# A change to a kernel

A Trainium2 kernel in raw Bass. Each change is traced through the code before it is run; then its result is given, and at the end why.

## The inputs

From the reference program:

~~~python
kernel_name = 'mk_adaln_attn_ffn_d1_seqx_r8_9083c5'
~~~

The reference program's inputs, by name, type and shape:

~~~text
x: float32 [64, 32, 128]
cond_1024: float32 [64, 128]
mask_Bx1x1xS_ff0: float32 [64, 1, 1, 32]
L0_cond_c_attn_w: float32 [128, 384]
L0_cond_c_attn_b: float32 [384]
L0_cond_c_proj_w: float32 [128, 128]
L0_cond_c_proj_b: float32 [128]
L0_cond_uk_w: float32 [128, 128]
L0_cond_uk_b: float32 [128]
L0_cond_uv_w: float32 [128, 128]
L0_cond_uv_b: float32 [128]
L0_attn_q_proj_w: float32 [128, 128]
L0_attn_k_proj_w: float32 [128, 128]
L0_attn_v_proj_w: float32 [128, 128]
L0_attn_b_proj_w: float32 [4, 128]
L0_attn_q_conv_w: float32 [128, 4]
L0_attn_k_conv_w: float32 [128, 4]
L0_attn_v_conv_w: float32 [128, 4]
L0_attn_fir_short_w: float32 [4, 32, 7]
L0_attn_fir_long_w: float32 [4, 32, 31]
L0_attn_alpha: float32 [4, 1]
L0_attn_gmix_w1: float32 [256, 128]
L0_attn_gmix_b1: float32 [256]
L0_attn_gmix_w2: float32 [16, 256]
L0_attn_gmix_b2: float32 [16]
L0_attn_o_norm_w: float32 [32]
L0_attn_o_proj_w: float32 [128, 128]
L0_cond2_WQ_w: float32 [128, 1024]
L0_cond2_WQ_b: float32 [1024]
L0_cond2_WK_w: float32 [128, 1024]
L0_cond2_WK_b: float32 [1024]
L0_cond2_WV_w: float32 [128, 1024]
L0_cond2_WV_b: float32 [1024]
L0_cond2_WO_w: float32 [1024, 128]
L0_cond2_WO_b: float32 [128]
L0_ffn_router_w: float32 [8, 128]
L0_ffn_router_b: float32 [8]
L0_ffn_fc1_w: float32 [8, 512, 128]
L0_ffn_fc1_b: float32 [8, 512]
L0_ffn_fc2_w: float32 [8, 128, 512]
L0_ffn_fc2_b: float32 [8, 128]
L0_ffn_layer_scale: float32 [8, 128]
~~~

## The kernel

This version passes the check below. Parts that the changes do not touch are left out, as marked.

~~~python
import numpy as np
import concourse.bass as bass
from concourse import mybir
from contextlib import ExitStack
NB, L, D = 64, 32, 128
N = NB * L
P = 128
T = N // P
J = P // L
CH = 4
NC = N // CH
H1, D1 = 16, 8
G1 = 4
K1 = L + 1
H2, D2 = 4, 32
# ... lines 16 to 22 left out
TH, NH = T // 2, N // 2
# ... lines 24 to 47 left out
def program(nc, xT, w, cst, mask, fc1, fc2, xscr, yscr, nscr, vscr, uscr, zscr, out):
    fp32, i32 = mybir.dt.float32, mybir.dt.int32
    ALU, ACT, AX = mybir.AluOpType, mybir.ActivationFunctionType, mybir.AxisListType
# ... lines 51 to 53 left out
    with ctx:
        def sb(name, cols, parts=P, dt=fp32):
            return ctx.enter_context(nc.sbuf_tensor(name, [parts, cols], dt))
        def sem(name):
            return ctx.enter_context(nc.semaphore(name))
        W = sb("W", WW)
        Cn = sb("Cn", CW)
        XT = sb("XT", N)
        hT = sb("hT", N)
        Z2 = sb("Z2", T * P, 64)
        kimg = sb("kimg", NB)
# ... lines 65 to 67 left out
        SM = sb("SM", 2464)
        AR = sb("AR", AREA)
        PS = ctx.enter_context(nc.psum_tensor("PS", [P, 8, 512], fp32))
        def wt(name, a=0, b=None):
            o, n = wo[name]
            return W[:, o + a:o + (n if b is None else b)]
        def cs(name, a=0, b=None):
            o, n = co[name]
            return Cn[:, o + a:o + (n if b is None else b)]
# ... lines 77 to 84 left out
        def br(at, n):
            return AR[:, AREA_A + at:AREA_A + at + n]
        def bank(i, cols=512, at=0):
            return PS[:, i, at:at + cols]
        Qd = ar(0, 4096).rearrange("p (g n) -> p g n", g=G1)
        K0 = ar(4096, 1056).rearrange("p (g t k) -> p g t k", g=G1, t=TH)
# ... lines 91 to 108 left out
        pre = [br(1120 * i, 1120).rearrange("p (b l) -> p b l", b=NB // 2) for i in range(3)]
        qkv = [br(3360 + NH * i, NH) for i in range(3)]
        qkv3 = [x.rearrange("p (b l) -> p b l", b=NB // 2) for x in qkv]
        sqr = [br(0, NH), br(NH, NH)]
        g1T = br(0, 2 * NH).rearrange("p (m n) -> p m n", m=2)
        fl = br(2240, NH).rearrange("p (b l) -> p b l", b=NB // 2)
        O = br(3360, NH).rearrange("p (t h c) -> p t h c", t=TH, h=H2)
        OS = br(4384, NH).rearrange("p (t h c) -> p t h c", t=TH, h=H2)
        OT = br(5408, NH)
        VB = br(6432, NH).rearrange("p (h t c) -> p h t c", h=H2, t=TH)
# ... lines 119 to 125 stand in the diff
        UT = br(12576, NH).rearrange("p (h t c) -> p h t c", h=H2, t=TH)
        GA = br(13600, 2048).rearrange("p (h t n) -> p h t n", h=H2, t=TH)
        BR = br(15648, 4096).rearrange("p (t r h c) -> p t r h c", t=TH, r=4, h=H2)
        beta, nk, nq, cf1, cf2 = (small(TH * H2).rearrange("p (h t) -> p h t", h=H2) for _ in range(5))
        gate, mu, sd, bmx = (small(TH * 16).rearrange("p (t r h) -> p t r h", t=TH, r=4) for _ in range(4))
# ... lines 131 to 170 left out
        s_x = [sem(f"x{c}_in") for c in range(CH)]
        s_img, s_imgsb = sem("img_ps"), sem("img_sb")
        s_qp, s_kp, s_qsw, s_ksw = sem("q_ps"), sem("k_ps"), sem("q_swz"), sem("k_swz")
        s_zero, s_k00 = sem("zeroed"), sem("k_img_slot")
        s_vie, s_z1p, s_z1 = sem("vie"), sem("z1_ps"), sem("z1_sb")
        s_ak, s_ak3, s_z2p, s_z2s, s_z2d, s_z2 = sem("ak_ps"), sem("ak_sb"), sem("z2_ps"), sem("z2_sb"), sem("z2_dram"), sem("z2_in")
        s_mk = sem("mask_sum")
        a_kx, a_s, a_s1, a_mx, a_s3, a_p, a_pn, a_xr = (sem(f"a_{n}") for n in ("kx", "s", "s1", "mx", "s3", "p", "pn", "xr"))
        a_pie, a_t, a_pt, a_v, a_vt, a_vx, a_pv, a_at, a_h, a_hs = (
            sem(f"a_{n}") for n in ("pie", "t", "pt", "v", "vt", "vx", "pv", "at", "h", "hs"))
# ... lines 181 to 189 stand in the diff
             "q qs k ks kx t ts s s1 mx s3 p pn ptc pie ptd pit pits pv at y ys yt ytm lg zero").split())
# ... lines 191 to 194 left out
        d_ga = [sem(f"d_ga{c}") for c in range(CH)]
        block = ctx.enter_context(nc.Block())
        USES = []
        for half in range(2):
# ... lines 199 to 202 left out
        def use(half, name, n=0):
            i = USES.index((half, name, n))
            return 6 + i % 2, b_full[i % 2], b_free[i % 2], i // 2 + 1
        def await_full(eng, *u):
            b, full, _, n = use(*u)
            eng.wait_ge(full, n)
            return b
        def await_freed(eng, *u):
            _, _, free, n = use(*u)
            eng.wait_ge(free, n)
        def freed(ins, *u):
            ins.then_inc(use(*u)[2], 1)
# ... lines 215 to 275 left out
        def _(pool):
            mv = mask.rearrange("(t j) k -> j t k", j=J)
            pool.memset(Mk[:, :, :], 0.0).then_inc(s_mk, 1)
            pool.memset(Qd, 0.0).then_inc(s_zero, 1)
            pool.wait_ge(s_mk, 1)
            for j in range(J):
                pool.dma_start(Mk[32 * j:32 * j + 32, :, 1:K1], mv[j:j + 1].broadcast_to([32, T, L])).then_inc(s_am, 16)
            pool.wait_ge(s_c, 16)
            pool.wait_ge(s_imgsb, 2)
            pool.tensor_tensor(vie, vimg[:, :].rearrange("p (b o) -> p b o", o=1).broadcast_to([P, NB, H1]),
                               cs("hm16").rearrange("p (o h) -> p o h", o=1).broadcast_to([P, NB, H1]), ALU.mult).then_inc(s_vie, 1)
            pool.wait_ge(s_am, 16 * J)
# ... lines 288 to 296 stand in the diff
                                   hm4, ALU.mult).then_inc(a_kx, 1)
            def repeat(t):
                pool.wait_ge(s_x[t // 4], 16)
                if t >= 1:
                    pool.wait_ge(a_v, t)
                pool.tensor_copy(Xr, XT[:, t * P:(t + 1) * P].rearrange("p (j o n) -> p j o n", j=J, o=1).broadcast_to([P, J, 4, L])).then_inc(a_xr, 1)
            def shift(t):
                pool.wait_ge(a_mx, t + 1)
                pool.tensor_tensor(S2[:, t % 2], S2[:, t % 2], mx1[:, t % 2].rearrange("p (h o) -> p h o", o=1).broadcast_to([P, H1, K1]),
                                   ALU.subtract).then_inc(a_s3, 1)
# ... lines 307 to 312 left out
            def tile1(t):
                if t < T:
                    expand(t)
                    repeat(t)
                if 1 <= t <= T:
                    values(t - 1)
                    shift(t - 1)
            def q_sum(half):
                for i in range(1, 4):
# ... lines 322 to 324 left out
                    pool.tensor_tensor(qkv3[0], qkv3[0], prod[i % 2], ALU.add).then_inc(b_qa, 1)
            def v_scaled(half):
                pool.wait_ge(b_coef, half + 1)
                for c in range(2):
                    await_freed(pool, half, f"vt{c}")
                if half:
                    pool.wait_ge(b_solved, 1)
                pool.tensor_tensor(VB, BR[:, :, 2].rearrange("p t h c -> p h t c"),
                                   cf1.rearrange("p h (t o) -> p h t o", o=1).broadcast_to([P, H2, TH, D2]), ALU.mult).then_inc(b_vb, 1)
            def couplings(half):
# ... lines 335 to 353 stand in the diff
                    v = BR[:, 4 * g:4 * g + 4, 0:1]
                    pool.tensor_tensor(v.rearrange("p t r h c -> p t (r h) c"), v.rearrange("p t r h c -> p t (r h) c"),
                                       gate[:, 4 * g:4 * g + 4, 0:1].rearrange("p t r (h o) -> p t (r h) o", o=1).broadcast_to([P, 4, H2, D2]), ALU.mult).then_inc(b_mixp, 1)
            def zero3():
                pool.wait_ge(a_h, T)
                pool.wait_ge(a_s, T)
                pool.memset(kx3, 0.0).then_inc(c_zero, 1)
                pool.memset(Zt, 0.0).then_inc(d_zt, 1)
            def shift3(t):
                pool.wait_ge(c_mx, t + 1)
                pool.tensor_tensor(Sc, Sc, mx3.rearrange("p (h o) -> p h o", o=1).broadcast_to([P, H3, K3]), ALU.subtract).then_inc(c_s3, 1)
            def diag3(t):
# ... lines 366 to 368 left out
                pool.tensor_tensor(PTd, PTc.rearrange("p (h o q) -> p h o q", h=H3, o=1).broadcast_to([P, H3, 2, L]),
                                   cs("jm2").rearrange("p (o i u) -> p o i u", o=1, u=1).broadcast_to([P, H3, 2, L]), ALU.mult).then_inc(c_ptd, 1)
            def tile3(t):
                if t >= 1:
                    diag3(t - 1)
                if t < T:
# ... lines 375 to 381 stand in the diff
                    piece(0)
# ... lines 383 to 404 left out
                                            in_offset=bass.IndirectOffsetOnAxis(ap=gI[:, s * T + t:s * T + t + 1], axis=0)).then_inc(d_ga[t // 4], 16)
# ... lines 406 to 431 stand in the diff
                    pe.wait_ge(s_z1, t // 4 - 1)
                ins = mm(PS[0:64, 6 + (t // 4) % 2, (t % 4) * P:(t % 4 + 1) * P], vie[:, J * t:J * t + J, :], wt("cproj"), start=True, stop=True)
# ... lines 434 to 442 left out
            def image_output(r):
                pe.wait_ge(s_ak3, 2)
                if r:
                    pe.wait_ge(s_z2s, 1)
                for i in range(8):
                    h = 8 * r + i
                    o = 64 * (h % 2)
                    ins = mm(PS[0:64, 6 + (h % 2), (i // 2) * P:(i // 2 + 1) * P], av3[o:o + 64, (h // 2) * NB:(h // 2 + 1) * NB],
                             wt("wo3", (h // 2) * P, (h // 2 + 1) * P)[o:o + 64], start=True, stop=True)
# ... lines 452 to 459 stand in the diff
                             Kx[:, t % 2, g].rearrange("p h k -> p (h k)"), start=True, stop=True)
                ins.then_inc(a_s, 1)
            def v_rows(t):
                pe.wait_ge(a_xr, t + 1)
# ... lines 464 to 470 stand in the diff
                ins.then_inc(a_v, 1)
            def turn(t):
# ... lines 473 to 479 left out
                pe.transpose(PS[0:64, 4, 0:P], Pie1[:, t % 2].rearrange("p j h -> p (j h)"), ident).then_inc(a_t, 1)
# ... lines 481 to 490 left out
            def project(t):
                pe.wait_ge(a_at, t + 1)
                mm(PS[:, 4, P:2 * P], Z1[:, t, :], PiT1[0:64, t % 2], start=True, stop=False)
# ... lines 494 to 502 stand in the diff
                    weigh(t - 2)
                    project(t - 2)
                if 1 <= t <= T:
                    turn(t - 1)
# ... lines 507 to 511 left out
            def filled(ins, half, name, n=0):
# ... lines 513 to 519 stand in the diff
                        pe.wait_ge(a_hs, 4 * n + 4)
                        b = take(half, name, c)
                        filled(mm(bank(b), wt(name + "pT"), hT[:, n * NC:(n + 1) * NC], start=True, stop=True), half, name, c)
            def v_turn(half):
# ... lines 524 to 535 left out
            def norms(half):
# ... lines 537 to 542 left out
            def gram(half, name, lhs, rhs):
                for h in range(H2):
                    b = take(half, name, h)
                    for t in range(TH):
                        for f in range(2):
                            c0 = t * P + 64 * f
# ... lines 549 to 557 stand in the diff
                    m, c = n // 2, n % 2
                    b = take(half, "g1", n)
                    filled(mm(bank(b), wt("gw1T", m * P, (m + 1) * P), hT[:, (2 * half + c) * NC:(2 * half + c + 1) * NC], start=True, stop=True), half, "g1", n)
                for n in (2, 3):
                    await_freed(pe, half, "g1", n)
# ... lines 563 to 567 left out
            def filters_turn(half):
# ... lines 569 to 576 left out
            def read_out(half):
# ... lines 578 to 586 left out
            def out_proj(half):
                for c in range(2):
                    pe.wait_ge(b_on, 2 * half + c + 1)
# ... lines 590 to 593 left out
                for c in range(2):
                    await_freed(pe, half, "ot", c)
                    b = take(half, "op", c)
                    filled(mm(bank(b), wt("opT"), OT[:, c * NC:(c + 1) * NC], start=True, stop=True), half, "op", c)
# ... lines 598 to 605 stand in the diff
                    pe.wait_ge(c_ys, t)
                pe.transpose(PS[0:64, 4, 0:P], Pie3.rearrange("p j h -> p (j h)"), ident).then_inc(c_pit, 1)
# ... lines 608 to 640 left out
            def turn3(t):
                pe.wait_ge(c_ys, t + 1)
                pe.transpose(bank(5, P), YT, ident)
                mm(bank(5, E, P), YT, wt("rwT"), start=True, stop=True).then_inc(c_yt, 1)
            def tile3(t):
                if t < T:
                    if t % (T // CH) == 0:
                        await_freed(pe, t // TH, "op", t // 4 % 2)
# ... lines 649 to 660 stand in the diff
                    scores3(t)
                if t >= 1:
                    output3(t - 1)
                    turn3(t - 1)
            image_values()
            for t in range(TH):
                tile1(t)
# ... lines 668 to 684 stand in the diff
                tile3(t)
# ... lines 686 to 688 left out
            mm(bank(2, 2 * T * E), cs("ones"), ohf, start=True, stop=True).then_inc(d_cum, 1)
# ... lines 690 to 723 left out
        def _(act):
            A = act.activation
            act.wait_ge(s_w, 16)
# ... lines 727 to 741 stand in the diff
                if t >= 2:
                    act.wait_ge(a_pie, t - 1)
                A(P1[:, t % 2].rearrange("p h k -> p (h k)"), S2[:, t % 2].rearrange("p h k -> p (h k)"), ACT.Exp).then_inc(a_p, 1)
            def turned(t):
# ... lines 746 to 748 left out
                A(PT1[:, t % 2].rearrange("p g n -> p (g n)"), bank(2), ACT.Copy).then_inc(a_pt, 1)
                if t >= 2:
                    act.wait_ge(a_h, t - 1)
                A(PiT1[0:64, t % 2], PS[0:64, 4, 0:P], ACT.Copy).then_inc(a_pt, 1)
            def weighed(t):
                act.wait_ge(a_pv, t + 1)
                A(aT1[:, t % 2], bank(5, P), ACT.Copy).then_inc(a_at, 1)
            def projected(t):
# ... lines 757 to 764 stand in the diff
                    weighed(t - 2)
# ... lines 766 to 771 stand in the diff
                act.wait_ge(b_pad, half + 1)
                for i, name in ((2, "v"), (1, "k"), (0, "q")):
                    for c in range(2):
                        b = await_full(act, half, name, c)
                        out_of_bank(pre[i][:, 16 * c:16 * c + 16, 3:PADW], bank(b).rearrange("p (b l) -> p b l", l=L), half, name, c)
            def v_rows_out(half):
                act.wait_ge(b_cv, 2 * half + 1)
                A(qkv[2], qkv[2], ACT.Silu).then_inc(b_silu, 1)
                act.wait_ge(b_cv, 2 * half + 2)
# ... lines 781 to 787 left out
                for c in range(2):
                    b = await_full(act, half, f"vt{c}")
# ... lines 790 to 792 left out
                b = await_full(act, half, "beta")
                freed(A(beta, bank(b, TH * H2).rearrange("p (t h) -> p h t", h=H2), ACT.Sigmoid), half, "beta")
            def squares(half):
                act.wait_ge(b_silu, 3 * half + 3)
                A(sqr[1], qkv[1], ACT.Square).then_inc(b_sq, 1)
                A(sqr[0], qkv[0], ACT.Square).then_inc(b_sq, 1)
# ... lines 799 to 806 stand in the diff
                        A(prod[lag % 2][:, :, 0:L - lag], qkv3[2][:, :, 0:L - lag], ACT.Copy, scale=wt("firs", 6 - lag, 7 - lag)).then_inc(b_fm, 1)
                    else:
                        A(fs, qkv3[2], ACT.Copy, scale=wt("firs", 6, 7)).then_inc(b_fm, 1)
            def gelus(half):
                for n in range(4):
# ... lines 812 to 827 stand in the diff
                A(gate, gate, ACT.Exp).then_inc(b_exp, 1)
            def finish(half):
                act.wait_ge(b_mix, half + 1)
                A(OS, O, ACT.Square).then_inc(b_osq, 1)
                act.wait_ge(b_ors, 2 * half + 1)
                A(oms, oms, ACT.Sqrt).then_inc(b_ors, 1)
                for c in range(2):
# ... lines 835 to 842 stand in the diff
            def softexp3(t):
# ... lines 844 to 847 left out
            def image3s(t):
                act.wait_ge(c_pit, t + 1)
                A(PiT3, PS[0:64, 4, 0:P], ACT.Copy).then_inc(c_pits, 1)
# ... lines 851 to 863 left out
            def tile3(t):
                if t < T:
                    if t == 0:
                        act.wait_ge(c_zero, 1)
                    project3s(t, qs, "bq3", c_q, c_qs)
                if t >= 1:
                    image3s(t - 1)
                if t < T:
                    if t >= 1:
                        act.wait_ge(c_kx, t)
                    project3s(t, kpl, "bk3", c_k, c_ks)
                if t >= 1:
                    weighed3(t - 1)
                if t < T:
                    keys3s(t)
                if t >= 1:
# ... lines 880 to 886 stand in the diff
            act.wait_ge(s_wb, 16)
# ... lines 888 to 893 left out
            for t in range(TH):
                tile1(t)
                if t in (1, 3):
                    r = t // 2
                    act.wait_ge(s_z2p, r + 1)
                    for o in range(2):
# ... lines 900 to 917 stand in the diff
                tile3(t)
# ... lines 919 to 925 left out
        def _(dve):
            chain = [0]
            def link(ins):
# ... lines 929 to 948 stand in the diff
                    dve.scalar_tensor_tensor(out=S2[:, t % 2, 8 * i:8 * i + 8, :], in0=PS[:, i, 0:264].rearrange("p (h k) -> p h k", h=8),
                                             scalar=float(1.0 / np.sqrt(np.float32(D1))),
                                             in1=cs("c01").rearrange("p (o k) -> p o k", o=1).broadcast_to([P, 8, K1]),
                                             op0=ALU.mult, op1=ALU.mult).then_inc(a_s1, 1)
                dve.wait_ge(a_s1, 2 * t + 2)
                link(dve.tensor_tensor(S2[:, t % 2], S2[:, t % 2], Mk[:, t:t + 1, :].broadcast_to([P, H1, K1]), ALU.add))
                dve.tensor_reduce(mx1[:, t % 2], S2[:, t % 2], AX.X, ALU.max).then_inc(a_mx, 1)
# ... lines 956 to 961 left out
            def norm1(t):
# ... lines 963 to 967 left out
                dve.tensor_tensor(Pn1.rearrange("p (h k) -> p h k", h=H1), P1[:, t % 2, :, 1:K1],
                                  rs1.rearrange("p (h o) -> p h o", o=1).broadcast_to([P, H1, L]), ALU.mult).then_inc(a_pn, 1)
# ... lines 970 to 994 stand in the diff
                for name in ("beta", "nk", "nq"):
                    await_freed(dve, half, name)
                dve.reciprocal(nq, nq)
# ... lines 998 to 1009 stand in the diff
                    dve.wait_ge(b_silu, 3 * half + 1)
                    link(dve.tensor_scalar(fl, v, wt("firl", 30, 31), None, ALU.mult))
                for lag in range(max(a, 1), b):
                    ins = dve.scalar_tensor_tensor(out=fl[:, :, lag:L], in0=v[:, :, 0:L - lag], scalar=wt("firl", 30 - lag, 31 - lag),
                                                   in1=fl[:, :, lag:L], op0=ALU.mult, op1=ALU.add)
                    if lag < 30:
                        link(ins)
# ... lines 1017 to 1025 stand in the diff
                    dve.wait_ge(b_pn, 16 * J * (half + 1))
                for j in range(a, b):
                    m = L - 1 - j
                    link(dve.tensor_tensor(tmpU[:, 0:m, :], PN[:, j + 1:L, j:j + 1].broadcast_to([P, m, D2]),
                                           U[:, j:j + 1, :].broadcast_to([P, m, D2]), ALU.mult))
                    ins = dve.tensor_tensor(U[:, j + 1:L, :], U[:, j + 1:L, :], tmpU[:, 0:m, :], ALU.add)
                    if j < L - 2:
                        link(ins)
                    else:
                        ins.then_inc(b_solved, 1)
            def stats(half):
                for name in ("fs", "fl"):
                    for c in range(2):
                        await_freed(dve, half, name, c)
                for g in range(2):
                    t = slice(4 * g, 4 * g + 4)
# ... lines 1042 to 1047 stand in the diff
                    b = await_full(dve, half, "o", n)
                    o = slice(64 * f, 64 * f + 64)
                    freed(dve.tensor_tensor(BR[o, 4 * c:4 * c + 4, 3], PS[o, b, :].rearrange("p (t h c) -> p t h c", t=4, h=H2),
                                            nq[o, :, 4 * c:4 * c + 4].rearrange("p h (t u) -> p t h u", u=1).broadcast_to([64, 4, H2, D2]), ALU.mult), half, "o", n)
                for n in range(2, 4):
# ... lines 1053 to 1066 stand in the diff
                link(dve.tensor_scalar(bmx, bmx, 1.0 / 3.0, None, ALU.mult))
                al = wt("alphar").rearrange("p (o u h) -> p o u h", o=1, u=1).broadcast_to([P, TH, 4, H2])
# ... lines 1069 to 1072 left out
                dve.tensor_tensor(gate, gate, bc(lmx), ALU.subtract).then_inc(b_ee, 1)
            def mixed(half):
                bc = lambda x: x.rearrange("p t (o h) -> p t o h", o=1).broadcast_to([P, TH, 4, H2])
                dve.wait_ge(b_exp, half + 1)
# ... lines 1077 to 1123 left out
            def norm3(t):
# ... lines 1125 to 1132 left out
                dve.tensor_tensor(Pie3, sm3.rearrange("p (o h) -> p o h", o=1).broadcast_to([P, J, H3]),
                                  cs("jm4").rearrange("p (j o) -> p j o", o=1).broadcast_to([P, J, H3]), ALU.mult).then_inc(c_pie, 1)
                dve.wait_ge(c_pn, t + 1)
                if t >= 1:
                    dve.wait_ge(c_ptd, t)
                dve.transpose(PTc, Pn3).then_inc(c_ptc, 1)
# ... lines 1139 to 1155 stand in the diff
                tile1(t)
            dve.wait_ge(s_wb, 16)
            dve.wait_ge(s_z2d, 16)
# ... lines 1159 to 1176 stand in the diff
                tile3(t)
            dve.wait_ge(c_lg, T)
# ... lines 1179 to 1181 left out
            dve.tensor_tensor(LG, LG, eb(lm), ALU.subtract).then_inc(d_ex, 1)
# ... lines 1183 to 1207 left out
            st = lambda x: x.rearrange("p (s t) -> p s t", s=2)
# ... lines 1209 to 1277 left out
def kernel(**inputs):
# ... lines 1279 to 1284 left out
    A, G, S, F = "L0_cond_", "L0_attn_", "L0_cond2_", "L0_ffn_"
# ... lines 1286 to 1318 left out
~~~

## The check

Each version is built for the chip and then run in the instruction-level simulator with its race detector on. The run must end, and the outputs must be finite and agree with the reference within bounds. A version can fail by a data race, a semaphore race, a deadlock, NaN or inf, wrong values, a read of memory that it has not written, or a refusal by the build. The simulator fills memory that was never written with NaN and refuses most reads of bytes that still belong to an earlier tile. The race detector takes semaphore waits and drains, with what follows from them, as order. Queue order serves between TensorE's matmuls and transposes, except in the row-tile case below; on another engine it does not order a compute instruction's write after an earlier compute instruction's read, whatever the distance. It also counts as data races, when nothing orders them, two engines on one PSUM bank and 32-partition quadrant, reads included; two matmuls from different row tiles of one tiling mode into one bank and quadrant; and two Pool instructions in which different Q7 cores both read or both write the same 16 partitions, the cores being counted from each operand's start partition. A wait on an engine's compute instruction covers its earlier compute instructions. Most reads of SBUF or PSUM bytes last written under another tensor's name are refused, padding included.

## Change 1, to the kernel above

~~~diff
--- before.py
+++ after.py
@@ -119,7 +119,8 @@
         PN = br(6432, NH).rearrange("p (i k) -> p i k", i=L)
         U = br(7456, NH).rearrange("p (i c) -> p i c", i=L)
         prod = [br(8480 + NH * i, NH).rearrange("p (b l) -> p b l", b=NB // 2) for i in range(2)]
-        DV = br(8480, 2 * NH).rearrange("p (s n) -> p s n", s=4)
+        DV = br(8480, 3 * NH).rearrange("p (t r c) -> p t r c", t=TH, r=3)
+        DD = br(2240, NH).rearrange("p (t h c) -> p t h c", t=TH, h=H2)
         fs = br(10528, NH).rearrange("p (b l) -> p b l", b=NB // 2)
         GN = br(11552, 2048).rearrange("p (h t n) -> p h t n", h=H2, t=TH)
         tmpU = br(11552, 31 * L).rearrange("p (i c) -> p i c", i=31)
@@ -181,9 +182,9 @@
         ch_v, ch_a = sem("dve_chain"), sem("act_chain")
         b_full, b_free = [sem(f"b_full{i}") for i in range(2)], [sem(f"b_free{i}") for i in range(2)]
         (b_pad, b_cv, b_silu, b_qm, b_qa, b_sq, b_coef, b_vb, b_gsc, b_vd, b_u0, b_nd, b_pn, b_solved, b_ud,
-         b_fm, b_fa, b_fl, b_st, b_dev, b_dsq, b_std, b_stds, b_ee, b_exp, b_wts, b_mixp, b_mix, b_osq, b_ors, b_on,
+         b_fm, b_fa, b_fl, b_st, b_dev, b_dd, b_ddsq, b_dsq, b_std, b_stds, b_ee, b_exp, b_wts, b_mixp, b_mix, b_osq, b_ors, b_on,
          b_utm) = (sem(f"b_{n}") for n in (
-             "pad cv silu qm qa sq coef vb gsc vd u0 nd pn solved ud fm fa fl st dev dsq std stds ee exp wts "
+             "pad cv silu qm qa sq coef vb gsc vd u0 nd pn solved ud fm fa fl st dev dd ddsq dsq std stds ee exp wts "
              "mixp mix osq ors on utm").split())
         (c_q, c_qs, c_k, c_ks, c_kx, c_t, c_ts, c_s, c_s1, c_mx, c_s3, c_p, c_pn, c_ptc, c_pie, c_ptd, c_pit, c_pits, c_pv, c_at,
          c_y, c_ys, c_yt, c_ytm, c_lg, c_zero) = (sem(f"c_{n}") for n in (
@@ -288,9 +289,9 @@
             pool.tensor_tensor(Mk[:, :, :], Mk[:, :, :], cs("nonc").rearrange("p (o k) -> p o k", o=1).broadcast_to([P, T, K1]), ALU.add).then_inc(s_mk, 1)
             hm4 = cs("hm4").rearrange("p (o h u) -> p o h u", o=1, u=1).broadcast_to([P, G1, 4, K1])
             def expand(t):
-                if t % TH == 0:
-                    pool.wait_ge(s_k00, 16 * (t // TH + 1))
-                    pool.wait_ge(s_ksw, 16 * (t // TH + 1))
+                if t % 4 == 0:
+                    pool.wait_ge(s_k00, 16 * (t // 4 + 1))
+                    pool.wait_ge(s_ksw, 16 * (t // 4 + 1))
                 if t >= 2:
                     pool.wait_ge(a_s, t - 1)
                 pool.tensor_tensor(Kx[:, t % 2], K0[:, :, t % TH, :].rearrange("p g (o k) -> p g o k", o=1).broadcast_to([P, G1, 4, K1]),
@@ -335,19 +336,17 @@
                 for h in range(H2):
                     await_freed(pool, half, "gn", h)
                     pool.tensor_tensor(GN[:, h], GN[:, h], cf2[:, h].rearrange("p (t o) -> p t o", o=1).broadcast_to([P, TH, 64]), ALU.mult).then_inc(b_gsc, 1)
-            def short_sum(half):
-                for lag in range(1, 7):
+            def short_sum(half, a, b):
+                for lag in range(a, b):
                     pool.wait_ge(b_fm, 7 * half + lag + 1)
                     if lag > 1:
                         pool.wait_ge(b_fa, 6 * half + lag - 1)
                     pool.tensor_tensor(fs[:, :, lag:L], fs[:, :, lag:L], prod[lag % 2][:, :, 0:L - lag], ALU.add).then_inc(b_fa, 1)
             def deviations(half):
-                for i in range(TH):
-                    pool.wait_ge(b_st, 2 * half + i // 4 + 1)
-                    if i >= 4:
-                        pool.wait_ge(b_std, TH * half + i - 3)
-                    pool.tensor_tensor(DV[:, i % 4].rearrange("p (r c) -> p r c", c=D2), BR[:, i].rearrange("p r h c -> p (r h) c"),
-                                       mu[:, i].rearrange("p r (h o) -> p (r h) o", o=1).broadcast_to([P, 16, D2]), ALU.subtract).then_inc(b_dev, 1)
+                pool.wait_ge(b_st, half + 1)
+                for t in range(TH):
+                    pool.tensor_tensor(DV[:, t].rearrange("p r (h c) -> p (r h) c", h=H2), BR[:, t, 0:3].rearrange("p r h c -> p (r h) c"),
+                                       mu[:, t, 0:3].rearrange("p r (h o) -> p (r h) o", o=1).broadcast_to([P, 12, D2]), ALU.subtract).then_inc(b_dev, 1)
             def mix(half):
                 pool.wait_ge(b_wts, half + 1)
                 for g in range(2):
@@ -375,7 +374,8 @@
                     shift3(t)
             for t in range(TH + 1):
                 tile1(t)
-            PIECES = ((), (q_sum,), (), (v_scaled, couplings), (short_sum,), (), (), (deviations,))
+            PIECES = ((), (q_sum,), (lambda h: short_sum(h, 1, 3),), (v_scaled, couplings, lambda h: short_sum(h, 3, 5)),
+                      (lambda h: short_sum(h, 5, 7),), (), (deviations,), ())
             for i, pieces in enumerate(PIECES):
                 tile1(TH + 1 + i)
                 for piece in pieces:
@@ -406,26 +406,17 @@
         @block.tensor
         def _(pe):
             mm = pe.matmul
-            def q_proj(half):
-                if half:
-                    pe.wait_ge(a_s1, T)
-                for c in range(2):
-                    n = 2 * half + c
-                    pe.wait_ge(s_x[n], 16)
-                    ins = mm(bank(c), wt("wqkv", 0, D), XT[:, n * NC:(n + 1) * NC], start=True, stop=True)
-                ins.then_inc(s_qp, 1)
-            def k_proj(half):
-                if half:
-                    pe.wait_ge(s_qsw, 32)
-                for c in range(2):
-                    n = 2 * half + c
-                    ins = mm(bank(c if half else 2 + c), wt("wqkv", D, 2 * D), XT[:, n * NC:(n + 1) * NC], start=True, stop=True)
-                ins.then_inc(s_kp, 1)
+            def q_proj(n):
+                pe.wait_ge(s_x[n], 16)
+                mm(bank(n if n < 2 else 6), wt("wqkv", 0, D), XT[:, n * NC:(n + 1) * NC], start=True, stop=True).then_inc(s_qp, 1)
+            def k_proj(n):
+                mm(bank(2 + n if n < 2 else 7), wt("wqkv", D, 2 * D), XT[:, n * NC:(n + 1) * NC], start=True, stop=True).then_inc(s_kp, 1)
             pe.wait_ge(s_w, 16)
             mm(bank(4, NB), wt("ukT"), wt("condT"), start=True, stop=True)
             mm(bank(4, NB, NB), wt("uvT"), wt("condT"), start=True, stop=True).then_inc(s_img, 1)
-            q_proj(0)
-            k_proj(0)
+            for n in range(2):
+                q_proj(n)
+                k_proj(n)
             pe.wait_ge(s_vie, 1)
             for t in range(T):
                 if t % 4 == 0 and t >= 8:
@@ -452,8 +443,10 @@
                 ins.then_inc(s_z2p, 1)
             def scores(t):
                 pe.wait_ge(a_kx, t + 1)
-                pe.wait_ge(s_qsw, 16 * (t // TH + 1))
-                if t % TH:
+                pe.wait_ge(s_qsw, 16 * (t // 4 + 1))
+                if t == 0:
+                    pe.wait_ge(s_qsw, 32)
+                else:
                     pe.wait_ge(a_s1, 2 * t)
                 for g in range(G1):
                     ins = mm(PS[:, g // 2, (g % 2) * 132:(g % 2 + 1) * 132], Qd[:, g, (t % TH) * P:(t % TH + 1) * P],
@@ -464,7 +457,7 @@
                 if t >= 1:
                     pe.wait_ge(a_vt, t)
                 if t == 0:
-                    pe.wait_ge(s_ksw, 16)
+                    pe.wait_ge(s_ksw, 32)
                 for j in range(J):
                     ins = mm(PS[:, 3, j * P:(j + 1) * P], Xr[:, j].rearrange("p o n -> p (o n)"),
                              wt("wqkv", 2 * D, 3 * D), start=True, stop=True)
@@ -494,9 +487,15 @@
                 mm(PS[:, 4, P:2 * P], wt("cproj"), aT1[:, t % 2], start=False, stop=True).then_inc(a_h, 1)
             def tile1(t):
                 if t < T:
-                    if t == TH:
-                        q_proj(1)
-                        k_proj(1)
+                    if t in (5, 8):
+                        n = 2 if t == 5 else 3
+                        if n == 2:
+                            pe.wait_ge(s_z2s, 2)
+                        else:
+                            pe.wait_ge(s_qsw, 48)
+                            pe.wait_ge(s_ksw, 48)
+                        q_proj(n)
+                        k_proj(n)
                     scores(t)
                     v_rows(t)
                 if t >= 2:
@@ -513,7 +512,8 @@
                 ins.then_inc(use(half, name, n)[1], 1)
             def proj(half):
                 if half == 0:
-                    pe.wait_ge(s_z2s, 2)
+                    pe.wait_ge(s_qsw, 64)
+                    pe.wait_ge(s_ksw, 64)
                 for i, name in ((2, "v"), (1, "k"), (0, "q")):
                     for c in range(2):
                         n = 2 * half + c
@@ -549,9 +549,10 @@
                             ins = mm(PS[64 * f:64 * f + 64, b, 64 * t:64 * t + 64], lhs[32 * h:32 * h + 32, c0:c0 + 64],
                                      rhs[32 * h:32 * h + 32, c0:c0 + 64], start=True, stop=True)
                     filled(ins, half, name, h)
-            def grams(half):
+            def couplings(half):
                 pe.wait_ge(b_silu, 3 * half + 3)
                 gram(half, "gn", qkv[1], qkv[1])
+            def readings(half):
                 gram(half, "ga", qkv[1], qkv[0])
             def gates(half):
                 for n in range(4):
@@ -598,8 +599,11 @@
             def proj3(t, name, done):
                 x = XT[:, t * P:(t + 1) * P]
                 for c in range(C3):
+                    if name == "wk3" and c % 4 == 0:
+                        pe.wait_ge(c_qs, 2 * t + 1 + c // 4)
                     ins = mm(PS[:, c // 4, (c % 4) * P:(c % 4 + 1) * P], wt(name, c * P, (c + 1) * P), x, start=True, stop=True)
-                ins.then_inc(done, 1)
+                    if c % 4 == 3:
+                        ins.then_inc(done, 1)
             def image3(t):
                 pe.wait_ge(c_pie, t + 1)
                 if t >= 1:
@@ -649,12 +653,9 @@
                     if t >= 1:
                         pe.wait_ge(c_ts, 2 * t)
                     proj3(t, "wq3", c_q)
+                    proj3(t, "wk3", c_k)
                 if t >= 1:
                     image3(t - 1)
-                if t < T:
-                    pe.wait_ge(c_qs, 2 * t + 2)
-                    proj3(t, "wk3", c_k)
-                if t >= 1:
                     weigh3(t - 1)
                 if t < T:
                     keys3(t)
@@ -668,17 +669,17 @@
                 if t in (1, 3):
                     image_output(t // 2)
             tile1(TH)
-            PIECES = (proj, v_turn, norms, grams, gates, filters_turn, None, read_out)
-            for i, piece in enumerate(PIECES):
+            PIECES = ((proj,), (v_turn,), (norms,), (couplings,), (readings,), (gates, filters_turn), (), (read_out,))
+            for i, pieces in enumerate(PIECES):
                 tile1(TH + 1 + i)
-                if piece:
+                for piece in pieces:
                     piece(0)
             tile1(T + 1)
             out_proj(0)
             pe.wait_ge(s_z2, 16)
-            for i, piece in enumerate(PIECES):
+            for i, pieces in enumerate(PIECES):
                 tile3(i)
-                if piece:
+                for piece in pieces:
                     piece(1)
             out_proj(1)
             for t in range(TH, T + 1):
@@ -727,15 +728,15 @@
             act.wait_ge(s_img, 1)
             A(kimg[:, :], bank(4, NB), ACT.Identity, bias=wt("ukb")).then_inc(s_imgsb, 1)
             A(vimg[:, :], bank(4, NB, NB), ACT.Identity, bias=wt("uvb")).then_inc(s_imgsb, 1)
-            def k_swizzle(half):
-                act.wait_ge(s_kp, half + 1)
-                b = 0 if half else 2
-                kps = PS[:, b:b + 2, :].rearrange("p c (t j n) -> p c t j n", j=J, n=L)
-                if half:
-                    act.wait_ge(a_kx, TH)
+            def k_swizzle(n):
+                act.wait_ge(s_kp, n + 1)
+                kps = bank(2 + n if n < 2 else 7).rearrange("p (t j n) -> p t j n", j=J, n=L)
+                if n >= 2:
+                    act.wait_ge(a_kx, 4 * (n - 1))
+                s = 4 * (n % 2)
                 for g in range(G1):
                     for j in range(J):
-                        A(K0[32 * j:32 * j + 32, g, :, 1:K1].rearrange("p (c t) n -> p c t n", c=2), kps[32 * g:32 * g + 32, :, :, j, :], ACT.Identity,
+                        A(K0[32 * j:32 * j + 32, g, s:s + 4, 1:K1], kps[32 * g:32 * g + 32, :, j, :], ACT.Identity,
                           bias=wt("bk1")[32 * g:32 * g + 32]).then_inc(s_ksw, 1)
             def softexp(t):
                 act.wait_ge(a_s3, t + 1)
@@ -757,8 +758,6 @@
                 act.wait_ge(a_h, t + 1)
                 A(hT[:, t * P:(t + 1) * P], bank(4, P, P), ACT.Identity, bias=wt("cpb")).then_inc(a_hs, 1)
             def tile1(t):
-                if t == TH:
-                    k_swizzle(1)
                 if 1 <= t <= T:
                     softexp(t - 1)
                 if t >= 2:
@@ -766,6 +765,8 @@
                     projected(t - 2)
                 if 1 <= t <= T:
                     turned(t - 1)
+                if t in (5, 8):
+                    k_swizzle(2 if t == 5 else 3)
             def out_of_bank(dst, src, *u, func=ACT.Copy, **kw):
                 freed(A(dst, src, func, **kw), *u)
             def inputs(half):
@@ -799,8 +800,8 @@
                 for name, x in (("nk", nk), ("nq", nq)):
                     b = await_full(act, half, name)
                     freed(A(x, bank(b, TH * H2).rearrange("p (t h) -> p h t", h=H2), ACT.Sqrt), half, name)
-            def short_taps(half):
-                for lag in range(7):
+            def short_taps(half, a, b):
+                for lag in range(a, b):
                     if lag >= 3:
                         act.wait_ge(b_fa, 6 * half + lag - 2)
                     if lag:
@@ -812,16 +813,22 @@
                     m, c = n // 2, n % 2
                     b = await_full(act, half, "g1", n)
                     freed(A(g1T[:, m, c * NC:(c + 1) * NC], bank(b), ACT.Gelu, bias=wt("gb1", m, m + 1)), half, "g1", n)
+                b = await_full(act, half, "g2")
+                freed(A(gate.rearrange("p t r h -> p (t r h)"), bank(b, TH * H1), ACT.Copy), half, "g2")
             def rows_out(half):
                 for r, name in ((0, "fs"), (1, "fl")):
                     for c in range(2):
                         b = await_full(act, half, name, c)
                         freed(A(BR[:, 4 * c:4 * c + 4, r].rearrange("p t h c -> p t (h c)"), bank(b).rearrange("p (t n) -> p t n", n=P), ACT.Copy), half, name, c)
             def variances(half):
-                for i in range(TH):
-                    act.wait_ge(b_dev, TH * half + i + 1)
-                    A(DV[:, i % 4], DV[:, i % 4], ACT.Square).then_inc(b_dsq, 1)
-                act.wait_ge(b_std, TH * (half + 1))
+                for t in range(TH):
+                    act.wait_ge(b_dev, TH * half + t + 1)
+                    A(DV[:, t], DV[:, t], ACT.Square).then_inc(b_dsq, 1)
+            def delta_variance(half):
+                for g in range(2):
+                    act.wait_ge(b_dd, 2 * half + g + 1)
+                    A(DD[:, 4 * g:4 * g + 4], DD[:, 4 * g:4 * g + 4], ACT.Square).then_inc(b_ddsq, 1)
+                act.wait_ge(b_std, half + 1)
                 A(sd, sd, ACT.Sqrt, scale=1.0 / (D2 - 1)).then_inc(b_stds, 1)
             def gate_exp(half):
                 act.wait_ge(b_ee, half + 1)
@@ -835,8 +842,9 @@
                     b = await_full(act, half, "ot", c)
                     freed(A(OT[:, c * NC:(c + 1) * NC], bank(b), ACT.Copy, scale=wt("onw")), half, "ot", c)
             def project3s(t, dst, bias, ready, done):
-                act.wait_ge(ready, t + 1)
                 for c in range(C3):
+                    if c % 4 == 0:
+                        act.wait_ge(ready, 2 * t + 1 + c // 4)
                     ins = A(dst[:, c, :], PS[:, c // 4, (c % 4) * P:(c % 4 + 1) * P], ACT.Identity, bias=wt(bias, c, c + 1))
                     if c % 4 == 3:
                         ins.then_inc(done, 1)
@@ -880,7 +888,8 @@
                     out3(t - 1)
                 if t < T:
                     softexp3(t)
-            k_swizzle(0)
+            for n in range(2):
+                k_swizzle(n)
             for i in range(4):
                 act.wait_ge(s_z1p, i + 1)
                 A(Z1[:, 4 * i:4 * i + 4, :].rearrange("p t c -> p (t c)"), PS[0:64, 6 + i % 2, :], ACT.Copy).then_inc(s_z1, 1)
@@ -900,18 +909,21 @@
                         ins = A(Z2s[:, 8 * r + o:8 * r + 8:2, :], PS[0:64, 6 + o, :].rearrange("p (h c) -> p h c", c=P), ACT.Copy)
                     ins.then_inc(s_z2s, 1)
             tile1(TH)
-            PIECES = ((inputs,), (v_rows_out,), (squares,), (), (short_taps, gelus), (rows_out,), (), (variances,))
+            PIECES = ((inputs,), (v_rows_out,), (squares, lambda h: short_taps(h, 0, 3)), (lambda h: short_taps(h, 3, 5),),
+                      (lambda h: short_taps(h, 5, 7),), (gelus, rows_out), (variances,), ())
             for i, pieces in enumerate(PIECES):
                 tile1(TH + 1 + i)
                 for piece in pieces:
                     piece(0)
             tile1(T + 1)
+            delta_variance(0)
             gate_exp(0)
             finish(0)
             for i, pieces in enumerate(PIECES):
                 tile3(i)
                 for piece in pieces:
                     piece(1)
+            delta_variance(1)
             gate_exp(1)
             finish(1)
             for t in range(TH, T + 1):
@@ -929,20 +941,23 @@
                 chain[0] += 1
                 ins.then_inc(ch_v, 1)
                 dve.wait_ge(ch_v, chain[0])
-            def q_swizzle(half):
-                dve.wait_ge(s_qp, half + 1)
-                qps = PS[:, 0:2, :].rearrange("p c (t j n) -> p c t j n", j=J, n=L)
+            def q_swizzle(n):
+                dve.wait_ge(s_qp, n + 1)
+                qps = bank(n if n < 2 else 6).rearrange("p (t j n) -> p t j n", j=J, n=L)
+                s = n % 2
+                if n >= 2:
+                    dve.wait_ge(a_s, 4 * (n - 1))
                 for g in range(G1):
                     for j in range(J):
-                        dve.tensor_scalar(Qd[32 * j:32 * j + 32, g].rearrange("p (c t j n) -> p c t j n", c=2, j=J, n=L)[:, :, :, j, :],
-                                          qps[32 * g:32 * g + 32, :, :, j, :], wt("bq1")[32 * g:32 * g + 32], None, ALU.add).then_inc(s_qsw, 1)
+                        dve.tensor_scalar(Qd[32 * j:32 * j + 32, g].rearrange("p (s t j n) -> p s t j n", s=2, j=J, n=L)[:, s, :, j, :],
+                                          qps[32 * g:32 * g + 32, :, j, :], wt("bq1")[32 * g:32 * g + 32], None, ALU.add).then_inc(s_qsw, 1)
                 dve.wait_ge(s_imgsb, 2)
-                if half:
-                    dve.wait_ge(a_kx, TH)
+                if n >= 2:
+                    dve.wait_ge(a_kx, 4 * (n - 1))
                 for g in range(G1):
                     for j in range(J):
-                        dve.tensor_copy(K0[32 * j:32 * j + 32, g, :, 0],
-                                        kimg[32 * g:32 * g + 32, :].rearrange("p (s t j) -> p s j t", s=2, j=J)[:, half, j, :]).then_inc(s_k00, 1)
+                        dve.tensor_copy(K0[32 * j:32 * j + 32, g, 4 * s:4 * s + 4, 0],
+                                        kimg[32 * g:32 * g + 32, :].rearrange("p (n t j) -> p n j t", n=CH, j=J)[:, n, j, :]).then_inc(s_k00, 1)
             def mask1(t):
                 dve.wait_ge(a_s, t + 1)
                 for i in range(2):
@@ -970,25 +985,29 @@
                 link(dve.tensor_tensor(sm1, P1[:, t % 2, :, 0], rs1, ALU.mult))
                 dve.tensor_tensor(Pie1[:, t % 2], sm1.rearrange("p (o h) -> p o h", o=1).broadcast_to([P, J, H1]),
                                   cs("jm4").rearrange("p (j o) -> p j o", o=1).broadcast_to([P, J, H1]), ALU.mult).then_inc(a_pie, 1)
-            def tile1(t):
-                if t == TH:
-                    q_swizzle(1)
+            def tile1(t, fill_a=None, fill_b=None):
                 if t < T:
                     mask1(t)
+                if fill_a:
+                    fill_a(0)
+                if t < T:
                     values1(t)
+                if t in (5, 8):
+                    q_swizzle(2 if t == 5 else 3)
                 if 1 <= t <= T:
                     norm1(t - 1)
-            def convolve(half):
-                for i, name in ((2, "v"), (1, "k")):
-                    for c in range(2):
-                        await_freed(dve, half, name, c)
-                    y = qkv3[i]
-                    link(dve.tensor_scalar(y, pre[i][:, :, 0:L], wt("cw" + name, 0, 1), None, ALU.mult))
-                    for k in range(1, 4):
-                        ins = dve.scalar_tensor_tensor(out=y, in0=pre[i][:, :, k:k + L], scalar=wt("cw" + name, k, k + 1), in1=y, op0=ALU.mult, op1=ALU.add)
-                        if k < 3:
-                            link(ins)
-                    ins.then_inc(b_cv, 1)
+                if fill_b:
+                    fill_b(0)
+            def convolve(half, i, name):
+                for c in range(2):
+                    await_freed(dve, half, name, c)
+                y = qkv3[i]
+                link(dve.tensor_scalar(y, pre[i][:, :, 0:L], wt("cw" + name, 0, 1), None, ALU.mult))
+                for k in range(1, 4):
+                    ins = dve.scalar_tensor_tensor(out=y, in0=pre[i][:, :, k:k + L], scalar=wt("cw" + name, k, k + 1), in1=y, op0=ALU.mult, op1=ALU.add)
+                    if k < 3:
+                        link(ins)
+                ins.then_inc(b_cv, 1)
             def zero_pads(half):
                 dve.memset(br(0, 3360).rearrange("p (b l) -> p b l", l=PADW)[:, :, 0:3], 0.0).then_inc(b_pad, 1)
             def coefficients(half):
@@ -998,12 +1017,14 @@
                 link(dve.reciprocal(nk, nk))
                 link(dve.tensor_tensor(cf1, beta, nk, ALU.mult))
                 dve.tensor_tensor(cf2, cf1, nk, ALU.mult).then_inc(b_coef, 1)
-            def couple(half):
-                for G, name, m in ((GN, "gn", "maskn"), (GA, "ga", "maska")):
-                    for h in range(H2):
-                        b = await_full(dve, half, name, h)
-                        freed(dve.tensor_tensor(G[:, h], bank(b).rearrange("p (t n) -> p t n", n=64),
-                                                cs(m).rearrange("p (o n) -> p o n", o=1).broadcast_to([P, TH, 64]), ALU.mult), half, name, h)
+            def couple(half, name, lag=None):
+                G, m = (GN, "maskn") if name == "gn" else (GA, "maska")
+                for h in range(H2):
+                    b = await_full(dve, half, name, h)
+                    freed(dve.tensor_tensor(G[:, h], bank(b).rearrange("p (t n) -> p t n", n=64),
+                                            cs(m).rearrange("p (o n) -> p o n", o=1).broadcast_to([P, TH, 64]), ALU.mult), half, name, h)
+                    if lag:
+                        long_filter(half, lag + 2 * h, lag + 2 * h + 2)
             def long_filter(half, a, b):
                 v = qkv3[2]
                 if a == 0:
@@ -1017,9 +1038,9 @@
                     else:
                         ins.then_inc(b_fl, 1)
             def gate_in(half):
-                b = await_full(dve, half, "g2")
-                freed(dve.tensor_tensor(gate.rearrange("p t r h -> p t (r h)"), bank(b, TH * H1).rearrange("p (t n) -> p t n", t=TH),
-                                        wt("gb2r").rearrange("p (o n) -> p o n", o=1).broadcast_to([P, TH, H1]), ALU.add), half, "g2")
+                await_freed(dve, half, "g2")
+                g = gate.rearrange("p t r h -> p t (r h)")
+                dve.tensor_tensor(g, g, wt("gb2r").rearrange("p (o n) -> p o n", o=1).broadcast_to([P, TH, H1]), ALU.add)
             def solve(half, a, b):
                 if a == 0:
                     dve.wait_ge(b_u0, 16 * J * (half + 1))
@@ -1042,6 +1063,12 @@
                     x = BR[:, t, 0:3].rearrange("p t r h c -> p t (r h) c")
                     dve.tensor_reduce(bmx[:, t, 0:3].rearrange("p t r h -> p t (r h)"), x, AX.X, ALU.max)
                     link(dve.tensor_reduce(mu[:, t, 0:3].rearrange("p t r h -> p t (r h)"), x, AX.X, ALU.add))
+                dve.tensor_scalar(mu[:, :, 0:3], mu[:, :, 0:3], 1.0 / D2, None, ALU.mult).then_inc(b_st, 1)
+            def spreads(half):
+                dve.wait_ge(b_dsq, TH * (half + 1))
+                for g in range(2):
+                    t = slice(4 * g, 4 * g + 4)
+                    dve.tensor_reduce(sd[:, t, 0:3].rearrange("p t r h -> p t (r h)"), DV[:, t].rearrange("p t r (h c) -> p t (r h) c", h=H2), AX.X, ALU.add)
             def delta_stats(half):
                 for n in range(4):
                     c, f = n // 2, n % 2
@@ -1053,14 +1080,16 @@
                     await_freed(dve, half, "o", n)
                 for g in range(2):
                     t = slice(4 * g, 4 * g + 4)
-                    dve.tensor_reduce(bmx[:, t, 3], BR[:, t, 3], AX.X, ALU.max)
                     link(dve.tensor_reduce(mu[:, t, 3], BR[:, t, 3], AX.X, ALU.add))
-                    dve.tensor_scalar(mu[:, t], mu[:, t], 1.0 / D2, None, ALU.mult).then_inc(b_st, 1)
+                    link(dve.tensor_scalar(mu[:, t, 3], mu[:, t, 3], 1.0 / D2, None, ALU.mult))
+                    dve.tensor_tensor(DD[:, t], BR[:, t, 3], mu[:, t, 3].rearrange("p t (h o) -> p t h o", o=1).broadcast_to([P, 4, H2, D2]),
+                                      ALU.subtract).then_inc(b_dd, 1)
+                link(dve.tensor_reduce(bmx[:, :, 3], BR[:, :, 3], AX.X, ALU.max))
             def mixture(half):
-                for i in range(TH):
-                    dve.wait_ge(b_dsq, TH * half + i + 1)
-                    dve.tensor_reduce(sd[:, i], DV[:, i % 4].rearrange("p (r h c) -> p r h c", r=4, h=H2), AX.X, ALU.add).then_inc(b_std, 1)
-                dve.wait_ge(b_st, 2 * half + 2)
+                for g in range(2):
+                    dve.wait_ge(b_ddsq, 2 * half + g + 1)
+                    ins = dve.tensor_reduce(sd[:, 4 * g:4 * g + 4, 3], DD[:, 4 * g:4 * g + 4], AX.X, ALU.add)
+                ins.then_inc(b_std, 1)
                 link(dve.tensor_tensor(bmx, mu, bmx, ALU.add))
                 dve.wait_ge(b_stds, half + 1)
                 link(dve.tensor_tensor(bmx, bmx, sd, ALU.add))
@@ -1139,17 +1168,23 @@
             def logits3(t):
                 dve.wait_ge(c_ytm, t + 1)
                 dve.tensor_tensor(LG[:, t], bank(5, E, P), wt("rbr"), ALU.add).then_inc(c_lg, 1)
-            def tile3(t):
+            def tile3(t, fill_a=None, fill_b=None):
                 if t < T:
                     keys3(t)
+                if fill_a:
+                    fill_a(1)
+                if t < T:
                     mask3(t)
+                if fill_b:
+                    fill_b(1)
                 if t >= 1:
                     logits3(t - 1)
                 if t < T:
                     norm3(t)
             dve.wait_ge(s_w, 16)
             dve.wait_ge(s_zero, 1)
-            q_swizzle(0)
+            for n in range(2):
+                q_swizzle(n)
             dve.wait_ge(s_c, 16)
             dve.wait_ge(s_mk, 2)
             for t in range(TH):
@@ -1159,18 +1194,25 @@
             dve.wait_ge(s_z1, 4)
             zero_pads(0)
             tile1(TH)
-            pieces = (lambda h: convolve(h), lambda h: long_filter(h, 0, 11), lambda h: (long_filter(h, 11, 22), coefficients(h)),
-                      lambda h: (couple(h), long_filter(h, 22, 31)), lambda h: (gate_in(h), solve(h, 0, 5)), lambda h: solve(h, 5, 13),
-                      lambda h: solve(h, 13, L - 1), lambda h: (stats(h), delta_stats(h)))
-            for i, piece in enumerate(pieces):
-                tile1(TH + 1 + i)
-                piece(0)
+            PIECES = {3: (lambda h: couple(h, "gn", 20),), 4: (lambda h: couple(h, "ga"),), 6: (stats, gate_in), 7: (spreads, delta_stats)}
+            FILLS = ((lambda h: convolve(h, 2, "v"), lambda h: convolve(h, 1, "k")),
+                     (lambda h: long_filter(h, 0, 6), lambda h: long_filter(h, 6, 11)),
+                     (lambda h: long_filter(h, 11, 17), lambda h: (long_filter(h, 17, 20), coefficients(h))),
+                     (lambda h: long_filter(h, 28, 31), None),
+                     (lambda h: solve(h, 0, 3), lambda h: solve(h, 3, 6)),
+                     (lambda h: solve(h, 6, 10), lambda h: solve(h, 10, 15)),
+                     (lambda h: solve(h, 15, 21), lambda h: solve(h, 21, L - 1)))
+            for i in range(TH):
+                tile1(TH + 1 + i, *(FILLS[i - 1] if i else ()))
+                for piece in PIECES.get(i, ()):
+                    piece(0)
             for rest in (mixture, mixed, normalise, residual):
                 rest(0)
             zero_pads(1)
-            for i, piece in enumerate(pieces):
-                tile3(i)
-                piece(1)
+            for i in range(TH):
+                tile3(i, *(FILLS[i - 1] if i else ()))
+                for piece in PIECES.get(i, ()):
+                    piece(1)
             for rest in (mixture, mixed, normalise, residual):
                 rest(1)
             for t in range(TH, T + 1):
~~~

### Trace

1. The hunks in order.
 - `DV` becomes `br(8480, 3 * NH)` as [t, r=3, c]. `DD` is new at `br(2240, NH)`.
 - Semaphores `b_dd` and `b_ddsq` are added, at the same position in both lists.
 - Pool: `expand` waits per four tiles, `short_sum` takes a lag range, `deviations` covers rows 0:3 only, and the pieces move.
 - PE: the q/k projections run per chunk n (banks 0–3, then 6/7), with new waits in `scores`, `v_rows` and `proj`. `grams` is split, `proj3` signals twice per tile, and wk3 moves before `image3`.
 - ACT: `k_swizzle(n)`, split `short_taps`, `g2` copied to `gate`, `delta_variance`, and half-tile waits in `project3s`.
 - DVE: `q_swizzle(n)`, fills inside tiles, `gate_in` in place, new `spreads` and a changed `delta_stats`.

2. Shapes. NH=1024, so `DV` spans 8480–11552. It covers `prod` (8480–10528) and `fs` (10528–11552) and stops where `GN`/`tmpU` starts. 8·3·128=3072 agrees. `DD` spans 2240–3264, the bytes of `fl` and part of `pre[2]`. Both overlaps need ordering.

3. Can `deviations` overwrite `fs` or `prod` while they are read? Pool waits `b_st` ≥ half+1. DVE raises it in `stats`, after `await_freed` on fs and fl. That freeing is ACT's copy of banks PE filled from `fs`, and fs needs Pool's last `short_sum`, which read `prod`. Pool's own write after read is therefore closed by a semaphore chain.

4. Can half 1 write `fs` or `prod` before half 0's `DV` is read? ACT passes `act.wait_ge(b_std, half + 1)` in `delta_variance(0)` before any half 1 piece. `b_std` sits on a DVE reduce issued after `spreads(0)`, and a wait covers earlier DVE work. Ordered.

5. `DD`: DVE writes it after fl was freed. ACT squares it after `b_dd` 2·half+g+1, DVE reduces it after `b_ddsq` 2·half+g+1, and `zero_pads(1)` then writes those columns. DVE's own read comes before that write: the reduce raises `b_std`, ACT raises `b_stds`, and DVE waits for it in `mixture`. Closed without leaning on queue order.

6. Counts of the statistics. `b_st` gets 1 per half, `b_dev` and `b_dsq` 8 per half, `b_dd` and `b_ddsq` 2, `b_std` 1. The waits are half+1, 8·half+t+1, 8·(half+1), 2·half+g+1 and half+1. They agree. Rows 0:3 of `sd` come from `spreads` and row 3 from `mixture`, so every element exists before ACT's Sqrt. `mu` row 3 is scaled separately and linked before `DD` reads it; the Pool reads only rows 0:3 at that time. `bmx` row 3 is linked.

7. Chunked q/k, first trips. q(0), q(1) fill banks 0, 1; k(0), k(1) fill 2, 3. `scores(0)` overwrites banks 0/1 after `s_qsw` 32, and `v_rows(0)` bank 3 after `s_ksw` 32. Each swizzle raises 16 (G1·J=4·4). `kimg` "(n t j)" indexes n·16+4t+j, the same element as before. `Qd[:, s, :, j, :]` and the K0 slots 4s..4s+4 are [32,4,32] and [32,4], matching their sources.

8. Chunk 2, at t=5: PE waits `s_z2s` 2, so the last evacuation of banks 6/7 is over. It fills 6 (q) and 7 (k). DVE rewrites Qd slots 0–3 after `a_s` 4. ACT and DVE rewrite K0 slots 0–3 after `a_kx` 4. Chunk 3, at t=8, waits both swizzle counts at 48; slots 4–7 wait `a_s` 8 and `a_kx` 8. `scores(8)` and `expand(8)` ask 48, and tile 12 asks 64. `proj(0)` waits 64 on both before it reuses the banks.

9. Could those waits form a cycle? At t=5 DVE's `q_swizzle(2)` needs only PE's projection and tiles 0–3. `norm1(4)`, `turn(4)`, `turned(4)` and then `k_swizzle(2)` follow. At t=8 PE's 48s come from tile 5, and `mask1(8)` needs `scores(8)`, issued after `q_proj(3)`. No cycle.

10. Bank uses 6/7 in `USES`: PE still takes v/k/q, vt, beta, norms, gn, ga, g1, g2, fs, fl, o, ot, op. The consumer of `g2` moves to ACT, between g1 and fs, in the same order. One fill per bank at a time keeps the counters serial.

11. Pieces by hand.
 - i=1: DVE convolves inside tile 10, after ACT's `inputs`.
 - i=2: ACT taps 0–2 follow `squares`, which waits `b_silu` 3; the printed lines place that after the q convolution, whose left-out waits use `prod`.
 - i=3: coefficients, then gn with lags 20–28; Pool scales; ACT lag 3 waits `b_fa` 1 and lag 4 waits 2, both from Pool i=2.
 - i=4: lags 28–30 raise `b_fl`; ga; Pool lags 5 and 6.
 - i=5: `filters_turn` has both sums; `solve(0,6)` starts after the DMAs.
 - i=6: `stats`, `deviations`, `variances`.
 - i=7: solve reaches j=30 and raises `b_solved`; `read_out` feeds `delta_stats`.

 Filter lags run 0–6–11–17–20–28–31 and solve steps 0–3–6–10–15–21–31, without gap. Half 1 with `tile3` follows the same order, and `mask3(t)` after fill_a needs only pieces of i−1 or earlier.

12. `gate`: ACT writes it in half 1 while half 0's value was read by DVE and Pool. ACT has passed `b_mix` ≥ 1 in `finish(0)`, raised after the mix. The lines of `mixed` that would show it waiting for `b_mixp` are left out, but the mix consumes the Pool's products. `gate_in` awaits g2 freed before adding, and later links precede its readers.

13. `proj3`: `done` rises at c=3 and c=7, so tile t gives 2t+1 and 2t+2, matching `project3s`. wk3 enters bank 0 after `c_qs` 2t+1 and bank 1 after 2t+2, so no bank is written while ACT still reads q. `image3` is evacuated from bank 4, as `image3s` shows. ACT's wait for `c_pit` comes after its q work, so wk3 first does not block it. Other waits on `c_q` or `c_k` in left-out lines cannot be checked.

14. Legality: the ACT copy of `g2` reads fp32 PSUM into SBUF, which the Trainium skill's PSUM page allows. Pool operands are all SBUF. `DD` and `BR` inputs start at partition 0.

15. Forecast: no printed line leaves an access open. The riskiest is `DV` over `fs`, closed going in by the fs/fl freeing before `b_st`, and going out by ACT's wait on `b_std`. What remains is the left-out lines. A pass is expected.

Verdict before the run: it passes the check (chance of passing: 83 in 100).

### Result

The version passed the check.

## Why change 1 passed

A near version failed with a data race:

~~~text
RaceCondition: Single-core race (core 0)
READ(SM) without proper synchronization with prior op WRITE(SM) which is DVE instruction #421, but this READ is only synchronized with DVE instructions through #420.
Prior Instruction I-6165 : DVE TensorReduce out=[dt.float32@SM_set+620:[[2464, 128], [16, 8], [1, 4]]] in=[dt.float32@AR_set+31232:[[34944, 128], [512, 8], [32, 4], [1, 32]]] op=AluOpType.max axis=AxisListType.X 
Current Instruction I-6170 : DVE TensorTensor out=[dt.float32@SM_set+608:[[2464, 128], [1, 128]]] in=[dt.float32@SM_set+352:[[2464, 128], [1, 128]], dt.float32@SM_set+608:[[2464, 128], [1, 128]]] op=AluOpType.add  update:S[dve_chain]++1
~~~

From that version to this one:

~~~diff
--- before.py
+++ after.py
@@ -1085,5 +1085,5 @@
                     dve.tensor_tensor(DD[:, t], BR[:, t, 3], mu[:, t, 3].rearrange("p t (h o) -> p t h o", o=1).broadcast_to([P, 4, H2, D2]),
                                       ALU.subtract).then_inc(b_dd, 1)
-                dve.tensor_reduce(bmx[:, :, 3], BR[:, :, 3], AX.X, ALU.max)
+                link(dve.tensor_reduce(bmx[:, :, 3], BR[:, :, 3], AX.X, ALU.max))
             def mixture(half):
                 for g in range(2):
~~~

The riskiest spot is row 3 of `bmx`. `delta_stats` now takes its maximum last, after both `b_dd` increments, and `mixture` opens its sums with `bmx = mu + bmx`. The waits on `b_ddsq` go back through ACT only to the `b_dd` subtracts, so they cover nothing issued after them. `b_std` is raised by a later reduce, but DVE waits for ACT's answer, `b_stds`, only after that add.

What closes it is `link(dve.tensor_reduce(bmx[:, :, 3], ...))`: `link` raises `ch_v` and waits for it at once. The near version lacked only that call. Its message names the pair: I-6165, a max reduce writing SM+620 in steps of 16 (row 3 of `bmx` at SM+608), and I-6170, the add reading SM+608. DVE was synchronized through #420, one short of #421; #420 is likely the last `b_dd` subtract.

Before the change, the reduce stood ahead of the linked `mu` reduce and the `b_st` increments, and `mixture` waited `b_st` to 2·half+2. That wait is gone.

The rule is the checker's: a DVE write needs a wait or an explicit drain before a DVE read of the same bytes. The Trainium skill's VectorE page says a same-engine read-after-write is unsafe without a wait, but its measured staleness vanished with one intervening op. Two `sd` reduces intervene here; the chip was not run.

The trace in hindsight. The forecast was right. Step 6 decided it, with "`bmx` row 3 is linked", though it did not say that moving the reduce behind the linked `mu` reduces, which had covered it before, had made that link necessary, and step 15 named `DV` over `fs` as riskiest instead.

Step 11 is false in "gn with lags 20–28": the range ends before 28, so lags 20 to 27 run there and lag 28 comes in i=4.

Steps 11, 12 and 13 rested in part on left-out lines: the q convolution, `mixed`, and other waits on `c_q` or `c_k`. The pass settles those doubts for the simulator only.

To carry over. When a change moves a DVE reduction behind the last semaphore increment of its group and drops the wait that covered it, check that its first DVE reader still has a wait reaching that very instruction.
